# PE waits that guard PSUM bank reuse in the query/key projection of `diff_project`

A Trainium2 kernel in raw Bass, reviewed for correctness before it was run.

## The reference

~~~python
import numpy as np
import jax
import jax.numpy as jnp
def _softmax(x, axis=-1):
    return jax.nn.softmax(x, axis=axis)
def _gelu(x):
    return jax.nn.gelu(x, approximate=True)
def _silu(x):
    return jax.nn.silu(x)
def _sigmoid(x):
    return jax.nn.sigmoid(x)
def _layernorm(x, axis=-1, eps=1e-05):
    m = jnp.mean(x, axis=axis, keepdims=True)
    v = jnp.var(x, axis=axis, keepdims=True)
    return (x - m) / jnp.sqrt(v + eps)
def _scatter_add(tgt, idx, src, axis=0):
    return tgt.at[idx].add(src)
def _segment_sum(src, seg, n):
    return jax.ops.segment_sum(src, seg, n)
kernel_name = 'mk_hybrid_d1_jaxref_r4_cda042'
def setup_inputs(seed: int=0):
    np.random.seed(seed)
    _w = jnp.asarray
    def _L0_attn_a_setup():
        import jax, jax.numpy as jnp
        import numpy as np
        NUM_HEADS = 16
        HIDDEN = 256
        HEAD_DIM = HIDDEN // NUM_HEADS
        GROUP_SIZE = 64
        def _attention(q, k, v, head_dim):
            scores = jnp.einsum('bghqd,bghkd->bghqk', q, k) / head_dim ** 0.5
            w = jax.nn.softmax(scores, axis=-1)
            return jnp.einsum('bghqk,bghkd->bghqd', w, v)
        key = jax.random.key(seed)
        k1, k2, k3 = jax.random.split(key, 3)
        hidden_states = jax.random.normal(k1, (2, 2048, HIDDEN), dtype=jnp.float32)
        w_qkv = jax.random.normal(k2, (3 * HIDDEN, HIDDEN), dtype=jnp.float32) * 0.02
        b_qkv = jax.random.normal(k3, (3 * HIDDEN,), dtype=jnp.float32) * 0.02
        return {'hidden_states': hidden_states, 'w_qkv': w_qkv, 'b_qkv': b_qkv}
    _L0_attn_a_in = _L0_attn_a_setup()
    def _L0_attn_b_setup():
        import jax, jax.numpy as jnp
        import numpy as np
        import math
        EMBED_DIM = 256
        NUM_HEADS = 16
        NUM_KV_HEADS = 16
        DEPTH = 12
        HEAD_DIM = EMBED_DIM // NUM_HEADS // 2
        LAMBDA_INIT = 0.8 - 0.6 * math.exp(-0.3 * DEPTH)
        EPS = 1e-05
        THETA = 0.0001
        def rope(q):
            b, s, h, d = q.shape
            pos = jnp.arange(s, dtype=jnp.float32)[:, None]
            freq = 1.0 / THETA ** (2.0 * jnp.arange(d // 2, dtype=jnp.float32) / d)
            ang = pos * freq
            cos = jnp.cos(ang)[None, :, None, :].astype(q.dtype)
            sin = jnp.sin(ang)[None, :, None, :].astype(q.dtype)
            qr = q.reshape(b, s, h, d // 2, 2)
            q0, q1 = (qr[..., 0], qr[..., 1])
            out = jnp.stack([q0 * cos - q1 * sin, q0 * sin + q1 * cos], axis=-1)
            return out.reshape(q.shape)
        key = jax.random.key(seed)
        ks = jax.random.split(key, 10)
        d = EMBED_DIM
        sd = 1.0 / math.sqrt(d)
        return {'x': jax.random.normal(ks[0], (1, 512, d), dtype=jnp.float32), 'Wq': jax.random.normal(ks[1], (d, d), dtype=jnp.float32) * sd, 'Wk': jax.random.normal(ks[2], (d, d), dtype=jnp.float32) * sd, 'Wv': jax.random.normal(ks[3], (d, d), dtype=jnp.float32) * sd, 'Wo': jax.random.normal(ks[4], (d, d), dtype=jnp.float32) * sd, 'lambda_q1': jax.random.normal(ks[5], (HEAD_DIM,), dtype=jnp.float32) * 0.1, 'lambda_k1': jax.random.normal(ks[6], (HEAD_DIM,), dtype=jnp.float32) * 0.1, 'lambda_q2': jax.random.normal(ks[7], (HEAD_DIM,), dtype=jnp.float32) * 0.1, 'lambda_k2': jax.random.normal(ks[8], (HEAD_DIM,), dtype=jnp.float32) * 0.1, 'subln_g': jnp.ones((2 * HEAD_DIM,), dtype=jnp.float32)}
    _L0_attn_b_in = _L0_attn_b_setup()
    def _L0_ffn_setup():
        import jax, jax.numpy as jnp
        import numpy as np
        B, S, DIM = (4, 1024, 256)
        BASE_COUPLING = 0.1
        NUM_CYCLES = 3
        def _gelu(x):
            return jax.nn.gelu(x, approximate=False)
        def _coupling_net(h, w1, b1, w2, b2, w3, b3, w4, b4):
            h = _gelu(h @ w1 + b1)
            h = _gelu(h @ w2 + b2)
            h = _gelu(h @ w3 + b3)
            return jax.nn.sigmoid(h @ w4 + b4)
        def _global_net(h, w1, b1, w2, b2, w3, b3):
            h = _gelu(h @ w1 + b1)
            h = _gelu(h @ w2 + b2)
            return jax.nn.sigmoid(h @ w3 + b3)
        def _twist(x):
            o_r, o_i, p_r, p_i = jnp.split(x, 4, axis=-1)
            return jnp.concatenate([p_r, -p_i, -o_r, o_i], axis=-1)
        key = jax.random.key(seed)
        ks = jax.random.split(key, 9)
        d = DIM
        def w(k, fan_in, fan_out):
            return jax.random.normal(k, (fan_in, fan_out), dtype=jnp.float32) / np.sqrt(fan_in).astype(np.float32)
        inp = {'x': jax.random.normal(ks[0], (B, S, d), dtype=jnp.float32)}
        cn_dims = [(d, d), (d, d // 2), (d // 2, d // 4), (d // 4, 1)]
        for i, (a, b) in enumerate(cn_dims):
            inp[f'cn_w{i + 1}'] = w(ks[1 + i], a, b)
            inp[f'cn_b{i + 1}'] = jnp.zeros((b,), dtype=jnp.float32)
        gc_dims = [(d, d // 2), (d // 2, d // 4), (d // 4, 1)]
        for i, (a, b) in enumerate(gc_dims):
            inp[f'gc_w{i + 1}'] = w(ks[5 + i], a, b)
            inp[f'gc_b{i + 1}'] = jnp.zeros((b,), dtype=jnp.float32)
        inp['adaptive_range'] = jnp.full((1,), 0.2, dtype=jnp.float32)
        return inp
    _L0_ffn_in = _L0_ffn_setup()
    _d = {'L0_attn_a_hidden_states': _L0_attn_a_in['hidden_states'], 'L0_attn_a_w_qkv': _L0_attn_a_in['w_qkv'], 'L0_attn_a_b_qkv': _L0_attn_a_in['b_qkv'], 'L0_attn_b_Wq': _L0_attn_b_in['Wq'], 'L0_attn_b_Wk': _L0_attn_b_in['Wk'], 'L0_attn_b_Wv': _L0_attn_b_in['Wv'], 'L0_attn_b_Wo': _L0_attn_b_in['Wo'], 'L0_attn_b_lambda_q1': _L0_attn_b_in['lambda_q1'], 'L0_attn_b_lambda_k1': _L0_attn_b_in['lambda_k1'], 'L0_attn_b_lambda_q2': _L0_attn_b_in['lambda_q2'], 'L0_attn_b_lambda_k2': _L0_attn_b_in['lambda_k2'], 'L0_attn_b_subln_g': _L0_attn_b_in['subln_g'], 'L0_ffn_cn_w1': _L0_ffn_in['cn_w1'], 'L0_ffn_cn_b1': _L0_ffn_in['cn_b1'], 'L0_ffn_cn_w2': _L0_ffn_in['cn_w2'], 'L0_ffn_cn_b2': _L0_ffn_in['cn_b2'], 'L0_ffn_cn_w3': _L0_ffn_in['cn_w3'], 'L0_ffn_cn_b3': _L0_ffn_in['cn_b3'], 'L0_ffn_cn_w4': _L0_ffn_in['cn_w4'], 'L0_ffn_cn_b4': _L0_ffn_in['cn_b4'], 'L0_ffn_gc_w1': _L0_ffn_in['gc_w1'], 'L0_ffn_gc_b1': _L0_ffn_in['gc_b1'], 'L0_ffn_gc_w2': _L0_ffn_in['gc_w2'], 'L0_ffn_gc_b2': _L0_ffn_in['gc_b2'], 'L0_ffn_gc_w3': _L0_ffn_in['gc_w3'], 'L0_ffn_gc_b3': _L0_ffn_in['gc_b3'], 'L0_ffn_adaptive_range': _L0_ffn_in['adaptive_range']}
    _x0 = _d['L0_attn_a_hidden_states']
    _d['L0_attn_a_hidden_states'] = jax.random.normal(jax.random.fold_in(jax.random.key(seed), 1), (16, 1024, 256), dtype=_x0.dtype)
    del _x0
    return _d
def reference(L0_attn_a_hidden_states, L0_attn_a_w_qkv, L0_attn_a_b_qkv, L0_attn_b_Wq, L0_attn_b_Wk, L0_attn_b_Wv, L0_attn_b_Wo, L0_attn_b_lambda_q1, L0_attn_b_lambda_k1, L0_attn_b_lambda_q2, L0_attn_b_lambda_k2, L0_attn_b_subln_g, L0_ffn_cn_w1, L0_ffn_cn_b1, L0_ffn_cn_w2, L0_ffn_cn_b2, L0_ffn_cn_w3, L0_ffn_cn_b3, L0_ffn_cn_w4, L0_ffn_cn_b4, L0_ffn_gc_w1, L0_ffn_gc_b1, L0_ffn_gc_w2, L0_ffn_gc_b2, L0_ffn_gc_w3, L0_ffn_gc_b3, L0_ffn_adaptive_range):
    def _L0_attn_a_ref(hidden_states, w_qkv, b_qkv):
        import jax, jax.numpy as jnp
        import numpy as np
        NUM_HEADS = 16
        HIDDEN = 256
        HEAD_DIM = HIDDEN // NUM_HEADS
        GROUP_SIZE = 64
        def _attention(q, k, v, head_dim):
            scores = jnp.einsum('bghqd,bghkd->bghqk', q, k) / head_dim ** 0.5
            w = jax.nn.softmax(scores, axis=-1)
            return jnp.einsum('bghqk,bghkd->bghqd', w, v)
        b, n, _ = hidden_states.shape
        h, d, G = (NUM_HEADS, HEAD_DIM, GROUP_SIZE)
        ng = n // G
        half = G // 2
        qkv = hidden_states @ w_qkv.T + b_qkv
        qkv = qkv.reshape(b, n, 3, h, d).transpose(2, 0, 3, 1, 4)
        q, k, v = (qkv[0], qkv[1], qkv[2])
        def grp(x):
            return x.reshape(b, h, ng, G, d).transpose(0, 2, 1, 3, 4)
        q, k, v = (grp(q), grp(k), grp(v))
        q1, q2 = (q[:, :, :, :half], q[:, :, :, half:])
        k1, k2 = (k[:, :, :, :half], k[:, :, :, half:])
        v1, v2 = (v[:, :, :, :half], v[:, :, :, half:])
        q2 = jnp.roll(q2, -half, axis=2)
        k2 = jnp.roll(k2, -half, axis=2)
        v2 = jnp.roll(v2, -half, axis=2)
        out1 = _attention(q1, k1, v1, d)
        out2 = _attention(q2, k2, v2, d)
        out = jnp.concatenate([out1, out2], axis=3)
        out = jnp.concatenate([out[:, :, :, :half], jnp.roll(out[:, :, :, half:], half, axis=2)], axis=3)
        out = out.transpose(0, 2, 1, 3, 4).reshape(b, n, h * d)
        return out
    def _L0_attn_b_ref(x, Wq, Wk, Wv, Wo, lambda_q1, lambda_k1, lambda_q2, lambda_k2, subln_g):
        import jax, jax.numpy as jnp
        import numpy as np
        import math
        EMBED_DIM = 256
        NUM_HEADS = 16
        NUM_KV_HEADS = 16
        DEPTH = 12
        HEAD_DIM = EMBED_DIM // NUM_HEADS // 2
        LAMBDA_INIT = 0.8 - 0.6 * math.exp(-0.3 * DEPTH)
        EPS = 1e-05
        THETA = 0.0001
        def rope(q):
            b, s, h, d = q.shape
            pos = jnp.arange(s, dtype=jnp.float32)[:, None]
            freq = 1.0 / THETA ** (2.0 * jnp.arange(d // 2, dtype=jnp.float32) / d)
            ang = pos * freq
            cos = jnp.cos(ang)[None, :, None, :].astype(q.dtype)
            sin = jnp.sin(ang)[None, :, None, :].astype(q.dtype)
            qr = q.reshape(b, s, h, d // 2, 2)
            q0, q1 = (qr[..., 0], qr[..., 1])
            out = jnp.stack([q0 * cos - q1 * sin, q0 * sin + q1 * cos], axis=-1)
            return out.reshape(q.shape)
        b, s, d = x.shape
        H, hd = (NUM_HEADS, HEAD_DIM)
        scaling = hd ** (-0.5)
        q = (x @ Wq).reshape(b, s, 2 * H, hd)
        k = (x @ Wk).reshape(b, s, 2 * NUM_KV_HEADS, hd)
        v = (x @ Wv).reshape(b, s, NUM_KV_HEADS, 2 * hd)
        q = rope(q).transpose(0, 2, 1, 3) * scaling
        k = rope(k).transpose(0, 2, 1, 3)
        v = v.transpose(0, 2, 1, 3)
        scores = jnp.einsum('bhqd,bhkd->bhqk', q, k)
        probs = jax.nn.softmax(scores.astype(jnp.float32), axis=-1).astype(scores.dtype)
        lam1 = jnp.exp(jnp.sum(lambda_q1 * lambda_k1))
        lam2 = jnp.exp(jnp.sum(lambda_q2 * lambda_k2))
        lam = (lam1 - lam2 + LAMBDA_INIT).astype(q.dtype)
        probs = probs.reshape(b, H, 2, s, s)
        w = probs[:, :, 0] - lam * probs[:, :, 1]
        attn = jnp.einsum('bhqk,bhkd->bhqd', w, v)
        rms = jax.lax.rsqrt(jnp.mean(attn * attn, axis=-1, keepdims=True) + EPS)
        attn = attn * rms * subln_g
        attn = attn * (1.0 - LAMBDA_INIT)
        attn = attn.transpose(0, 2, 1, 3).reshape(b, s, H * 2 * hd)
        return attn @ Wo
    def _L0_ffn_ref(x, cn_w1, cn_b1, cn_w2, cn_b2, cn_w3, cn_b3, cn_w4, cn_b4, gc_w1, gc_b1, gc_w2, gc_b2, gc_w3, gc_b3, adaptive_range):
        import jax, jax.numpy as jnp
        import numpy as np
        B, S, DIM = (4, 1024, 256)
        BASE_COUPLING = 0.1
        NUM_CYCLES = 3
        def _gelu(x):
            return jax.nn.gelu(x, approximate=False)
        def _coupling_net(h, w1, b1, w2, b2, w3, b3, w4, b4):
            h = _gelu(h @ w1 + b1)
            h = _gelu(h @ w2 + b2)
            h = _gelu(h @ w3 + b3)
            return jax.nn.sigmoid(h @ w4 + b4)
        def _global_net(h, w1, b1, w2, b2, w3, b3):
            h = _gelu(h @ w1 + b1)
            h = _gelu(h @ w2 + b2)
            return jax.nn.sigmoid(h @ w3 + b3)
        def _twist(x):
            o_r, o_i, p_r, p_i = jnp.split(x, 4, axis=-1)
            return jnp.concatenate([p_r, -p_i, -o_r, o_i], axis=-1)
        global_context = x.mean(axis=1, keepdims=True)
        gf = _global_net(global_context, gc_w1, gc_b1, gc_w2, gc_b2, gc_w3, gc_b3)
        out = x
        for _ in range(NUM_CYCLES):
            tf = _coupling_net(out, cn_w1, cn_b1, cn_w2, cn_b2, cn_w3, cn_b3, cn_w4, cn_b4)
            combined = 0.7 * gf + 0.3 * tf
            coupling = BASE_COUPLING + adaptive_range * (combined - 0.5) * 2.0
            out = out + coupling * _twist(out)
        return out
    x = L0_attn_a_hidden_states
    x = x + _L0_attn_a_ref(_layernorm(x, axis=-1), L0_attn_a_w_qkv, L0_attn_a_b_qkv)
    x = x + _L0_ffn_ref(_layernorm(x, axis=-1), L0_ffn_cn_w1, L0_ffn_cn_b1, L0_ffn_cn_w2, L0_ffn_cn_b2, L0_ffn_cn_w3, L0_ffn_cn_b3, L0_ffn_cn_w4, L0_ffn_cn_b4, L0_ffn_gc_w1, L0_ffn_gc_b1, L0_ffn_gc_w2, L0_ffn_gc_b2, L0_ffn_gc_w3, L0_ffn_gc_b3, L0_ffn_adaptive_range)
    x = x + _L0_attn_b_ref(_layernorm(x, axis=-1), L0_attn_b_Wq, L0_attn_b_Wk, L0_attn_b_Wv, L0_attn_b_Wo, L0_attn_b_lambda_q1, L0_attn_b_lambda_k1, L0_attn_b_lambda_q2, L0_attn_b_lambda_k2, L0_attn_b_subln_g)
    x = x + _L0_ffn_ref(_layernorm(x, axis=-1), L0_ffn_cn_w1, L0_ffn_cn_b1, L0_ffn_cn_w2, L0_ffn_cn_b2, L0_ffn_cn_w3, L0_ffn_cn_b3, L0_ffn_cn_w4, L0_ffn_cn_b4, L0_ffn_gc_w1, L0_ffn_gc_b1, L0_ffn_gc_w2, L0_ffn_gc_b2, L0_ffn_gc_w3, L0_ffn_gc_b3, L0_ffn_adaptive_range)
    return x
_drawn_inputs = setup_inputs
def setup_inputs(seed=0):
    import zlib
    import numpy as np
    out = dict(_drawn_inputs(seed))
    spreads = {'L0_attn_b_subln_g': (1.0, 0.6),
     'L0_ffn_cn_b1': (0.0, 0.8),
     'L0_ffn_cn_b2': (0.0, 2.0),
     'L0_ffn_cn_b3': (0.0, 2.0),
     'L0_ffn_gc_b1': (0.0, 0.8),
     'L0_ffn_gc_b2': (0.0, 0.8)}
    factors = {'L0_attn_b_lambda_q1': 8.0,
     'L0_attn_b_lambda_k1': 8.0,
     'L0_attn_b_lambda_q2': 8.0,
     'L0_attn_b_lambda_k2': 8.0,
     'L0_ffn_cn_w1': 4.473,
     'L0_ffn_cn_w2': 4.64,
     'L0_ffn_cn_w3': 3.668,
     'L0_ffn_cn_w4': 4.193,
     'L0_ffn_gc_w1': 8.0,
     'L0_ffn_gc_w2': 8.0,
     'L0_ffn_gc_w3': 3.593}
    for name, (base, spread) in spreads.items():
        noise = np.random.default_rng([zlib.crc32(name.encode()), seed]).standard_normal(out[name].shape)
        drawn = base * np.exp(spread * noise) if base else spread * noise
        out[name] = jnp.asarray(drawn.astype(out[name].dtype))
    for name, factor in factors.items():
        out[name] = (out[name] * factor).astype(out[name].dtype)
    return out
~~~

## The kernel before

This version failed with a data race:

~~~text
PsumBankConflict: PSUM bank conflict (core 0): PE WRITE(ps) and the earlier DVE READ(ps) both use PSUM bank 0, partitions 0-31, and nothing orders them: the earlier instruction is DVE instruction #406 and engine PE is only synchronized with DVE instructions through #405. Two engines may not access one 2048-byte PSUM bank within the same 32-partition quadrant at the same time, reads included and whether or not their bytes overlap (here partitions 0-127 on DVE and 0-127 on PE): the bank is one single-ported RAM per partition and the hardware does not arbitrate. On trn2 the NEFF runs to completion and NRT reports TRAINIUM_NC_ERROR_TYPE_PSUM_COLLISION (NRT_EXEC_COMPLETED_WITH_ERR, code 1004), a colliding read can return corrupted data and a colliding Activation or DVE write is mostly dropped; measured for every pairing of a PE write, an Activation read or write and a DVE read or write in one block, clean across quadrants and across banks. Order the two with a semaphore wait, or put them on different banks. (neuron-cc's scheduler fences such pairs, in a pass concourse does not run; Tile serializes the accesses to each PSUM bank.)
Prior Instruction I-2457 : DVE TensorTensor wait:S[dp_pj]>=1 out=[dt.float32@work_set+2048:[[17408, 128], [1, 1024]]] in=[dt.float32@ps_set:[[4096, 128], [1, 1024]], dt.float32@sinT_set:[[1024, 128], [1, 1024]]] op=AluOpType.mult  update:S[dp_rm]++1
[cut]
~~~

Parts that the change does not touch are left out, as marked.

~~~python
from contextlib import ExitStack
import concourse.bass as bass
from concourse import mybir
F32 = mybir.dt.float32
BF16 = mybir.dt.bfloat16
ALU = mybir.AluOpType
ACT = mybir.ActivationFunctionType
AX = mybir.AxisListType
P = 128
N, D = 1024, 256
T = N // P
C = D // P
HALF = 512
NB = N // HALF
EPS = 1e-5
LB = 32
LH = 16
LD = D // LH
LC = LH // C
RB = N // LD
DH = 32
DD = 8
DP = DD // 2
VH = DH // 2
VW = 32
G = 4
PS = 3
NG = DH // G
SLOTS = 3
PARTS = 3
Q_ROWS = [(0, 0, 1), (1, 0, 1), (2, 0, 2), (4, 1, 2)]
K_ROWS = [(0, 0, 3), (3, 0, 2), (5, 0, 1)]
KQ = 6 * DD
KM = KQ + PARTS
ROWS = 64
PB = 2
TT = PB * T
CH = PB * NB
LAMBDA_INIT = 0.8 - 0.6 * 2.718281828459045 ** (-0.3 * 12)
def build(nc, a, out, scratch, rows):
    B = a["x"].shape[0]
    PAIRS = B // PB
    with ExitStack() as ctx:
        def sb(name, shape, dt=F32):
            return ctx.enter_context(nc.sbuf_tensor(name, shape, dt))
        sems = []
        def sem(name):
            s = ctx.enter_context(nc.semaphore(name))
            sems.append(s)
            return s
        ps = ctx.enter_context(nc.psum_tensor("ps", [P, 8, HALF], F32))
# ... lines 52 to 228 left out
        def local_attention():
# ... lines 230 to 233 left out
            PT = [low[:, 2 * N * i:2 * N * (i + 1)].rearrange("p (h n) -> p h n", h=LH) for i in range(2)]
# ... lines 235 to 245 left out
            VB = 4
            KV = (2, 3, 0, 1)
            VR = T // 2
# ... lines 249 to 252 left out
            BLK = P // LB
            REGROUP = T + 3
# ... lines 255 to 459 left out
        def ffn(tag, q=None):
            CYCLES = 3
# ... lines 462 to 485 left out
            GROUPS = ((0, 1), (2, 3))
# ... lines 487 to 553 left out
                        act.wait_ge(s_g, 1)
                        act.activation(ga, ps[:, 7, 0:2], ACT.Gelu, bias=c1[:, 0:1], scale=1.0 / N).then_inc(s_ga, 1)
                        act.wait_ge(s_g, 2)
                        act.activation(gb, ps[0:64, 7, 2:4], ACT.Gelu, bias=c2[:, 0:1]).then_inc(s_ga, 1)
                        act.wait_ge(s_g, 3)
                        act.activation(gt, ps[:, 7, 4:6], ACT.Tanh, bias=hc3[:, 0:1], scale=0.5).then_inc(s_ga, 1)
                    def inner(i, group):
                        for n in group:
                            act.wait_ge(s_l2, CH * i + n + 1)
                            act.activation(a2[n], ps[:, 2 * n, :], ACT.Gelu, bias=b2[:, 0:1]).then_inc(s_a2, 1)
                        for n in group:
                            act.wait_ge(s_l3, CH * i + n + 1)
                            act.activation(a3[n], ps[0:64, 2 * n + 1, :], ACT.Gelu, bias=b3[:, 0:1]).then_inc(s_a3, 1)
                    def coupling(i, group):
                        for n in group:
                            act.wait_ge(s_l4, CH * i + n + 1)
                            act.activation(cr[i][n], ps[:, 2 * n, :], ACT.Tanh, bias=hb4[:, 0:1],
                                           scale=0.5).then_inc(s_th, 1)
                            if i == 0 and n == 0:
                                act.wait_ge(s_bs, 1)
                            act.wait_ge(s_th, CH * i + n + 1)
                            act.activation(cr[i][n], cr[i][n], ACT.Identity, bias=base[:, n // NB:n // NB + 1],
                                           scale=k3[:, 0:1]).then_inc(s_cr, 1)
                    def again(i, group):
                        for n in group:
                            act.wait_ge(s_pre, CH * i + n + 1)
                            for m in range(C):
                                act.activation(a1[n][:, m, :], pre[n][:, m, :], ACT.Gelu,
                                               bias=b1[:, m:m + 1]).then_inc(s_a1, 1)
                    def last(group):
                        for n in group:
                            act.wait_ge(s_col, n + 1)
                            act.activation(tz[:, 4 * n:4 * n + 4], ps[:, 2 * n + 1, 0:4], ACT.Tanh, bias=hb4[:, 0:1],
                                           scale=0.5).then_inc(s_tz, 1)
                    def scaled(b):
                        act.wait_ge(s_f, b + 1)
                        for t in range(0, T, 2):
                            act.activation(ah[:, T * b + t, :], h[:, T * b + t, :], ACT.Identity,
                                           scale=f5[b][:, t:t + 1]).then_inc(s_ah, 1)
                    A, Bg = GROUPS
                    for n in range(CH):
                        layer1(n)
                        if n == CH - 2:
                            pass
                    global_net()
                    for i in range(CYCLES - 1):
                        inner(i, A)
                        if i:
                            again(i - 1, Bg)
                        coupling(i, A)
                        inner(i, Bg)
                        again(i, A)
                        coupling(i, Bg)
                    i = CYCLES - 1
                    inner(i, A)
                    again(i - 1, Bg)
                    last(A)
                    inner(i, Bg)
                    scaled(0)
                    last(Bg)
                    scaled(1)
                @block.vector
                def _(v):
                    done = [0]
                    def link(ins):
                        done[0] += 1
                        ins.then_inc(s_v, 1)
                        v.wait_ge(s_v, done[0])
                    def rows_of(ap):
                        return ap[:, None, :].to_broadcast([P, C, HALF])
                    def couple(i, n):
                        v.wait_ge(s_cr, CH * i + n + 1)
                        if i:
                            v.wait_ge(s_y, n + 1)
                            v.wait_ge(s_a1, C * (CH + n + 1))
                        v.tensor_tensor(tmp[n], V[n], rows_of(cr[i][n]), ALU.mult).then_inc(s_tm, 1)
                        v.wait_ge(s_tm, CH * i + n + 1)
                        v.tensor_tensor(pre[n], (pre if i else U)[n], tmp[n], ALU.add).then_inc(s_pre, 1)
                    def turned(n):
                        v.wait_ge(s_q, n + 1)
                        v.tensor_tensor(V[n], V[n], U[n], ALU.subtract).then_inc(s_y, 1)
                    def factors(b):
                        ck1, ck2, ck3 = (ck[:, b, i, :] for i in range(CYCLES))
                        v.wait_ge(s_ck[b], 16 * (CYCLES - 1))
                        link(v.tensor_tensor(f1[b], ck1, ck2, ALU.mult))
                        link(v.tensor_scalar(f2[b], f1[b], -1.0, 1.0, ALU.mult, ALU.add))
                        link(v.tensor_tensor(f3[b], ck1, ck2, ALU.add))
                        v.wait_ge(s_tz, NB * (b + 1))
                        link(v.tensor_scalar(ck3, tz[:, T * b:T * (b + 1)], k3[:, 0:1], base[:, b:b + 1],
                                             ALU.mult, ALU.add))
                        v.tensor_tensor(f4[b], f3[b], ck3, ALU.mult).then_inc(s_v, 1)
                        done[0] += 1
                        link(v.tensor_tensor(f6[b], f2[b], ck3, ALU.mult))
                        v.tensor_tensor(f5[b], f2[b], f4[b], ALU.subtract).then_inc(s_f, 1)
                        link(v.tensor_tensor(f7[b], f6[b], f3[b], ALU.add))
                        link(v.tensor_scalar(f8[b], f7[b], -1.0, None, ALU.mult))
                        v.wait_ge(s_f, b + 1)
                    def blocks(y, t):
                        return y[:, t, :].rearrange("p (k q) -> p k q", k=4)
                    def add_twisted(b, t):
                        tt = T * b + t
                        hk, xk = blocks(h, tt), blocks(x, tt)
                        v.scalar_tensor_tensor(out=xk[:, 0:4:3, :], in0=hk[:, 2:0:-1, :], scalar=f7[b][:, t:t + 1],
                                               in1=xk[:, 0:4:3, :], op0=ALU.mult, op1=ALU.add).then_inc(s_p, 1)
                        v.scalar_tensor_tensor(out=xk[:, 1:3, :], in0=hk[:, 3::-3, :], scalar=f8[b][:, t:t + 1],
                                               in1=xk[:, 1:3, :], op0=ALU.mult, op1=ALU.add).then_inc(s_p, 1)
                        if t % 2:
                            v.wait_ge(s_p, 2 * tt + 2)
                            v.scalar_tensor_tensor(out=x[:, tt, :], in0=h[:, tt, :], scalar=f5[b][:, t:t + 1],
                                                   in1=x[:, tt, :], op0=ALU.mult, op1=ALU.add).then_inc(s_xo, 1)
                    def statistics(b):
                        for t in range(T * b, T * (b + 1)):
                            v.wait_ge((s_xt, s_xo)[t % 2], t // 2 + 1)
                            v.bn_stats(st[:, t, :], x[:, t, :])
                    def keep(n):
                        for m in range(C):
                            v.wait_ge(s_l1, 2 * C * n + C + m + 1)
                            v.tensor_copy(V[n][:, m, :], ps[:, 4 * (n % 2) + 2 + m, :]).then_inc(s_ev, 1)
                    for b in range(PB):
                        v.tensor_reduce(gm[:, :, b], hT[:, b, :, :], AX.X, ALU.add).then_inc(s_gm, 1)
                    for n in range(CH):
                        if n == CH - 1:
                            v.wait_ge(s_ga, 3)
                            link(v.tensor_tensor(gk, gt, k7[:, 0:1].to_broadcast([P, PB]), ALU.mult))
                            v.tensor_scalar(base, gk, 0.1, None, ALU.add).then_inc(s_bs, 1)
                        keep(n)
                    v.wait_ge(s_bs, 1)
                    v.wait_ge(s_ev, C * CH)
                    v.wait_ge(s_eu, C * CH)
                    for n in range(CH):
                        couple(0, n)
                    turned(0)
                    turned(1)
                    couple(1, 0)
                    couple(1, 1)
                    turned(2)
                    turned(3)
                    couple(1, 2)
                    couple(1, 3)
                    if q is not None:
                        v.wait_ge(s_in, 16)
                        for t in range(TT):
                            v.bn_stats(st[:, t, :], xin[:, t, :])
                    for b in range(PB):
                        factors(b)
                        for t in range(T):
                            add_twisted(b, t)
                        if q is None:
                            statistics(b)
                @block.gpsimd
                def _(pool):
                    for n in range(CH):
                        pool.wait_ge(s_pre, n + 1)
                        pool.tensor_tensor(U[n], U[n], cr[0][n][:, None, :].to_broadcast([P, C, HALF]),
                                           ALU.mult).then_inc(s_q, 1)
                    for t in range(0, TT, 2):
                        pool.wait_ge(s_ah, t // 2 + 1)
                        pool.wait_ge(s_p, 2 * t + 2)
                        pool.tensor_tensor(x[:, t, :], x[:, t, :], ah[:, t, :], ALU.add).then_inc(s_xt, 1)
                @block.sync
                def _(sp):
                    if q is not None:
                        sp.dma_start(xin[:, :, :], tokens(a["x"], (q + 1) % PAIRS, 0, TT)).then_inc(s_in, 16)
                    for i in range(CYCLES - 1):
                        for b in range(PB):
                            k = PB * i + b
                            sp.wait_ge(s_cr, CH * i + NB * (b + 1))
                            r0 = HALF * (CH * i + NB * b)
                            sp.dma_start(rows[i, b:b + 1, :], low[0:1, r0:r0 + N]).then_inc(s_rw, 16)
                            sp.wait_ge(s_rw, 16 * (k + 1))
                            sp.dma_start(ck[:, b, i, :], rows[i, b, :].rearrange("(t p) -> p t", p=P),
                                         allow_slow_non_contiguous=True).then_inc(s_ck[b], 16)
                    if q is not None:
                        for t in range(0, TT, 2):
                            sp.wait_ge(s_xt, t // 2 + 1)
                            sp.wait_ge(s_xo, t // 2 + 1)
                            sp.dma_start(tokens(out, q, t, t + 2), x[:, t:t + 2, :]).then_inc(s_out, 16)
                        sp.wait_ge(s_in, 16)
                        sp.wait_ge(s_out, 16 * TT // 2)
                    for b in range(PB):
                        sp.wait_ge(s_ck[b], 16 * (CYCLES - 1))
        def diff_project():
            UNITS = PB * 2
            room = [[work[:, (6 * i + k) * N:(6 * i + k + 1) * N] for k in range(6)] for i in range(2)]
            product = [r[0:4] for r in room]
            turned = [(r[0], r[2]) for r in room]
            rest = [r[4:6] for r in room]
            part = [y.bitcast(BF16).rearrange("p (c a n) -> p c a n", c=2, a=PARTS)
                    for y in (work[:, 12 * N:12 * N + PARTS * N], hh[:, 0:PARTS * N])]
            s_pj, s_rm, s_vj, s_ve, s_vz = sem("dp_pj"), sem("dp_rm"), sem("dp_vj"), sem("dp_ve"), sem("dp_vz")
            s_ra, s_c1, s_r1, s_c2, s_c3, s_wr = ([sem(f"dp_{n}{c}") for c in range(2)]
                                                 for n in ("ra", "c1", "r1", "c2", "c3", "wr"))
            BY_POOL = (0, 2)
            with nc.Block() as block:
                @block.tensor
                def _(pe):
                    def projected(i):
                        b, w = i // 2, (wq, wk)[i % 2]
                        for m in range(C):
                            if i >= 2:
                                pe.wait_ge(s_rm, 4 * (i - 2) + 2 * (m + 1))
                            for n in range(NB):
                                for c in range(C):
                                    mm = pe.matmul(ps[:, 4 * (i % 2) + m * NB + n, :], w[:, c, m * P:(m + 1) * P],
                                                   hT[:, b, c, half(n)], start=c == 0, stop=c == C - 1)
                            mm.then_inc(s_pj, 1)
                    def valued(b):
                        pe.wait_ge(s_rm, 4 * (UNITS - 1 + b))
                        for t in range(T):
                            for c in range(C):
                                mm = pe.matmul(ps[:, 4 * b + t // 2, (t % 2) * D:(t % 2 + 1) * D],
                                               hT[:, b, c, t * P:(t + 1) * P],
                                               wv[:, c, :], start=c == 0, stop=c == C - 1)
                            mm.then_inc(s_vj, 1)
                    for i in range(UNITS):
                        projected(i)
                    for b in range(PB):
                        valued(b)
                def rotated(eng, i, c):
                    eng.wait_ge(s_rm, 4 * i + 4)
                    eng.tensor_tensor(turned[i % 2][c], product[i % 2][2 * c], product[i % 2][2 * c + 1],
                                      ALU.subtract if c == 0 else ALU.add).then_inc(s_ra[c], 1)
                def remainder(eng, i, c):
                    eng.wait_ge(s_c1[c], i + 1)
                    eng.tensor_tensor(rest[i % 2][c], turned[i % 2][c], part[i % 2][:, c, 0, :],
                                      ALU.subtract).then_inc(s_r1[c], 1)
                def last_part(eng, i, c):
                    eng.wait_ge(s_c2[c], i + 1)
                    eng.tensor_tensor(part[i % 2][:, c, 2, :], rest[i % 2][c], part[i % 2][:, c, 1, :],
                                      ALU.subtract).then_inc(s_c3[c], 1)
                @block.vector
                def _(v):
                    def multiply(i):
                        if i >= 2:
                            for c in range(2):
                                v.wait_ge(s_c3[c], i - 1)
                        for k, (m, tab) in enumerate(((0, cosT), (1, sinT), (0, sinT), (1, cosT))):
                            v.wait_ge(s_pj, C * i + m + 1)
                            bank = 4 * (i % 2) + NB * m
                            v.tensor_tensor(product[i % 2][k],
                                            ps[:, bank:bank + NB, :].rearrange("p b n -> p (b n)"), tab[:, :],
                                            ALU.mult).then_inc(s_rm, 1)
                    for i in range(UNITS + 1):
                        if i < UNITS:
                            multiply(i)
                            rotated(v, i, 0)
                            if i not in BY_POOL:
                                rotated(v, i, 1)
                            remainder(v, i, 0)
                            last_part(v, i, 0)
                @block.gpsimd
                def _(pool):
                    pool.memset(vbuf[:, :], 0.0).then_inc(s_vz, 1)
                    pool.wait_ge(s_vz, 1)
                    pool.memset(vp[:, :, :, :, LD:LD + 1], 1.0).then_inc(s_vz, 1)
                    for i in range(UNITS):
                        if i in BY_POOL:
                            rotated(pool, i, 1)
                        remainder(pool, i, 1)
                        last_part(pool, i, 1)
                @block.scalar
                def _(act):
                    def kept(b):
                        act.wait_ge(s_vz, 2)
                        for t in range(0, T, 2):
                            act.wait_ge(s_vj, T * b + t + 2)
                            act.copy(vp[:, b, t:t + 2, :, 0:LD],
                                     ps[:, 4 * b + t // 2, :].rearrange("p (t h d) -> p t h d", t=2, h=VH))
                    for i in range(UNITS):
                        for c in range(2):
                            act.wait_ge(s_ra[c], i + 1)
                            if i >= 2:
                                act.wait_ge(s_wr[c], 16 * (i - 1))
                            act.copy(part[i % 2][:, c, 0, :], turned[i % 2][c]).then_inc(s_c1[c], 1)
                        for c in range(2):
                            act.wait_ge(s_r1[c], i + 1)
                            act.copy(part[i % 2][:, c, 1, :], rest[i % 2][c]).then_inc(s_c2[c], 1)
                    for b in range(PB):
                        kept(b)
                @block.sync
                def _(sp):
                    for i in range(UNITS):
                        b, u = i // 2, i % 2
                        for c in range(2):
                            sp.wait_ge(s_c3[c], i + 1)
                            sp.dma_start(scratch[b, u, :, c, :, :].rearrange("a r n -> r a n"),
                                         part[i % 2][:, c, :, :]).then_inc(s_wr[c], 16)
                    for c in range(2):
                        sp.wait_ge(s_wr[c], 16 * UNITS)
        nonloop = len(sems)
        s_tp, s_rz, s_nm, s_at, s_sq = (sem(f"do_{n}") for n in ("tp", "rz", "nm", "at", "sq"))
        s_ss, s_sv, s_pw, s_an = (sem(f"do_{n}") for n in ("ss", "sv", "pw", "an"))
        oT = hh[:, :].rearrange("p (g n) -> p g n", g=NG)
        HV = VH // 2
        taken = [PS * G * HALF]
        def place(size):
            taken[0] += size
            return work[:, taken[0] - size:taken[0]]
        attended = place(PB * T * D).rearrange("p (b t d) -> p b t d", b=PB, t=T)
        aT = place(PB * T * D).rearrange("p (b c n) -> p b c n", b=PB, c=C)
        nrm = [place(2 * P).rearrange("p (k d) -> p k d", d=LD) for _ in range(2)]
        diff = [place(P).rearrange("p (v d) -> p v d", d=LD) for _ in range(3)]
        sq = [place(P).rearrange("p (v d) -> p v d", d=LD) for _ in range(2)]
        rz = place(2 * T * DH // 2).rearrange("p (j k) -> p j k", j=2 * T)
        ss, sv, rr = (place(2 * T * HV).rearrange("p (j v) -> p j v", j=2 * T) for _ in range(3))
        raw = [place(DH // 2 * (LD + 1)).rearrange("p (k w) -> p k w", w=LD + 1) for _ in range(2)]
        enrm = place(2 * P).rearrange("p (k d) -> p k d", d=LD)
        elam, ediff, esq = (place(P).rearrange("p (v d) -> p v d", d=LD) for _ in range(3))
        esv, err = (place(HV) for _ in range(2))
        erz = place(DH // 2)
        def output_bank(j):
            return j % 2
        def turned_heads(pe, bank, j):
            g0, t = NG // 2 * (j // T), j % T
            for g in range(g0, g0 + NG // 2):
                mm = pe.transpose(ps[:, bank, (g - g0) * P:(g - g0 + 1) * P],
                                  oT[:, g, t * P:(t + 1) * P], ident[:, :])
            return mm
        def turn_output(pe, j):
            if j % T >= 2:
                pe.wait_ge(s_nm, j - 1)
            turned_heads(pe, output_bank(j), j).then_inc(s_tp, 1)
        def combine(v, j):
            v.wait_ge(s_tp, j + 1)
            src = ps[:, output_bank(j), :].rearrange("p (k w) -> p k w", w=VW)
            v.reciprocal(rz[:, j, :], src[:, :, LD]).then_inc(s_rz, 1)
            v.wait_ge(s_rz, j + 1)
            v.tensor_tensor(nrm[j % 2], src[:, :, 0:LD], rz[:, j, :][:, :, None].to_broadcast([P, DH // 2, LD]),
                            ALU.mult).then_inc(s_nm, 1)
            v.wait_ge(s_nm, j + 1)
            if j >= 3:
                v.wait_ge(s_sq, j - 2)
                v.wait_ge(s_an, j - 2)
            pair = nrm[j % 2].rearrange("p (v c) d -> p v c d", c=2)
            v.scalar_tensor_tensor(out=diff[j % 3], in0=pair[:, :, 1, :], scalar=nlam[:, 0:1],
                                   in1=pair[:, :, 0, :], op0=ALU.mult, op1=ALU.add).then_inc(s_at, 1)
        def square(pool, j):
            pool.wait_ge(s_at, j + 1)
            if j >= 2:
                pool.wait_ge(s_ss, j - 1)
            pool.tensor_tensor(sq[j % 2], diff[j % 3], diff[j % 3], ALU.mult).then_inc(s_sq, 1)
        def mean_square(v, j):
            v.wait_ge(s_sq, j + 1)
            v.tensor_reduce(ss[:, j, :], sq[j % 2], AX.X, ALU.add).then_inc(s_ss, 1)
            v.wait_ge(s_ss, j + 1)
            v.tensor_scalar(sv[:, j, :], ss[:, j, :], 1.0 / LD, EPS, ALU.mult, ALU.add).then_inc(s_sv, 1)
        def inverse_root(pool, j):
            pool.wait_ge(s_sv, j + 1)
            pool.tensor_tensor(rr[:, j, :], sv[:, j, :], nhalf[:, 0:HV], ALU.pow).then_inc(s_pw, 1)
        def heads_of(b, t, c):
            return attended[:, b, t, c * P:(c + 1) * P].rearrange("p (v d) -> p v d", d=LD)
        def normalise(v, j):
            t, c = j % T, j // T
            v.wait_ge(s_pw, j + 1)
            v.tensor_tensor(heads_of(1, t, c), diff[j % 3],
                            rr[:, j, :][:, :, None].to_broadcast([P, HV, LD]), ALU.mult).then_inc(s_an, 1)
        def diff_attention():
            prob = work[:, 0:PS * G * HALF].rearrange("p (s g n) -> p s g n", s=PS, g=G)
            s_op = [sem(f"da_op{i}") for i in range(SLOTS)]
            s_md = [sem(f"da_md{i}") for i in range(SLOTS)]
            s_ms = sem("da_ms")
            s_mr = sem("da_mr")
            s_mc = sem("da_mc")
            s_mt, s_mts = sem("da_mt"), sem("da_mts")
            s_sc, s_ex, s_pv, s_oe = sem("da_sc"), sem("da_ex"), sem("da_pv"), sem("da_oe")
            s_ch = sem("da_ch")
            DMAS = 2 * (len(Q_ROWS) + len(K_ROWS))
            STEPS = G * T
            GROUPS = PB * NG
            LAST = GROUPS * STEPS
            AHEAD = STEPS + 7
            TURN = 3
            CLOCK = range(-AHEAD, LAST + G + 2)
            CUTS = 5
            LINKS = 12
            EB, OB = (4, 5, 6), 7
            HEADS = (0, 2, 1, 3)
            HQ = HALF // 2
            ALONE = LAST - AHEAD + 4
            EARLY = [STEPS * g + o for g in range(NG // 2, NG // 2 + NG) for o in (6, 15)]
            scale = DD ** -0.5
            def max_tile(m):
                g, t, hl = m // STEPS, m % STEPS // G, HEADS[2 * (m % 2) + m % G // 2]
                return g, t, hl // 2, ROWS * (hl % 2)
            def exp_tile(k):
                u, hl = k // G, HEADS[k % G]
                return u, u // (NB * T), u // T % NB, u % T, hl
            def turns_until(e):
                return sum(1 for s in EARLY if s <= e)
            def slot_of(k):
                return k + turns_until(k // NB)
            def turn_slot(j):
                return NB * EARLY[j] + j
            def max_bank(m):
                return 2 * (m % 2)
            def output_step(e):
                j = e - ALONE
                return j // 4 if j % 4 == 0 and 0 <= j < 4 * T else None
            def turn_at(g):
                m = STEPS * (g + 1) + TURN
                return m, ps[0:PARTS * G * T, max_bank(m), 0:P // 2].bitcast(BF16)
# ... lines 955 to 1254 left out
def kernel(**inputs):
# ... lines 1256 to 1275 left out
    arrays = {
# ... lines 1277 to 1288 left out
        "rng": every(z[F + "adaptive_range"]), "gain": column(np.tile(z[Bb + "subln_g"], VH)),
# ... lines 1290 to 1299 left out
    for name, v in arrays.items():
        v = np.ascontiguousarray(v)
        ins["in_" + name] = v
        aps[name] = nc.dram_tensor("in_" + name, v.shape, mybir.dt.from_np(v.dtype), kind="ExternalInput").ap()
    shape = arrays["x"].shape
    out = nc.dram_tensor("out_0", shape, F32, kind="ExternalOutput").ap()
    scratch = nc.dram_tensor("scratch", (PB, 2, PARTS, 2, P, N), BF16, kind="Internal").ap()
    rows = nc.dram_tensor("rows", (2, PB, N), F32, kind="Internal").ap()
# ... lines 1308 to 1311 left out
~~~

## The change

`diff_project` computes Q and K projections for two batches in four units that alternate between PSUM banks 0-3 and 4-7, while VectorE multiplies each unit by the rotary tables. The change restates when TensorE may overwrite a bank pair from two units earlier. The threshold now follows VectorE's multiply order (m = 0, 1, 0, 1), so each half is released after its own last reader. TensorE can still refill the first half while the last multiply of the older unit runs.

~~~diff
--- before.py
+++ after.py
@@ -750,9 +750,9 @@
                     def projected(i):
                         b, w = i // 2, (wq, wk)[i % 2]
                         for m in range(C):
                             if i >= 2:
-                                pe.wait_ge(s_rm, 4 * (i - 2) + 2 * (m + 1))
+                                pe.wait_ge(s_rm, 4 * (i - 2) + 3 + m)
                             for n in range(NB):
                                 for c in range(C):
                                     mm = pe.matmul(ps[:, 4 * (i % 2) + m * NB + n, :], w[:, c, m * P:(m + 1) * P],
                                                    hT[:, b, c, half(n)], start=c == 0, stop=c == C - 1)
~~~

## The check

The check is the build for the chip, then a run in the instruction-level simulator with its race detector on. The run must end, and the outputs must be finite and agree with the reference within bounds. The ways it can end:

A. it passes
B. a data race: two accesses to the same memory (SBUF, PSUM or DRAM) that nothing orders, a PSUM bank conflict among them
C. a semaphore race: a wait that different increments can meet, or an increment or clear that is not ordered with a wait and can change what the wait sees
D. deadlock or hang: instructions wait on each other for ever, whether the build finds the cycle, the simulator stops, or the run times out
E. NaN or inf turns up in an output or on the way
F. wrong values: finite, but they differ from the reference by more than the check allows
G. a read of memory that was never written or still holds another tile's data, or an access out of bounds
H. the build refuses the kernel: no space, an operand or instruction that the hardware rules do not allow, or a check of the builder such as low-precision accumulation
I. the chip stops the program with an error

## The review, before the run

**PSUM banks in `projected`.** Unit i writes banks `4 * (i % 2) + m * NB + n`, so m=0 owns banks 0-1 (or 4-5) and m=1 owns 2-3 (or 6-7). `multiply` reads them in the order `((0, cosT), (1, sinT), (0, sinT), (1, cosT))` and increments `s_rm` once per multiply.

The last read of m=0 is therefore the third multiply and the last read of m=1 is the fourth. The new threshold `4 * (i - 2) + 3 + m` gives 3 and 4 for i=2, and 7 and 8 for i=3, exactly those reads. The old m=0 threshold was 2, which left the third multiply (VectorE #406 in the report) uncovered. The m=1 threshold has not changed.

Only VectorE increments `s_rm`, and it does so in program order, so the count identifies the reads. While the fourth multiply of unit 0 reads banks 2-3, TensorE may write banks 0-1. The Trainium skill's PSUM page calls different banks safe.

**`valued`.** `4 * (UNITS - 1 + b)` is 12 for b=0 and 16 for b=1. Banks 0-3 are last read by unit 2 (multiplies 9 to 12) and banks 4-7 by unit 3 (13 to 16). Both are covered. ScalarE's `kept` waits for `T * b + t + 2`, so both halves of a bank are finished before it reads. The second `start` in that bank clears only flags of a group already complete.

**`s_pj`.** There is one increment per (i, m), and the waits `C * i + m + 1` match. There is no cycle: TensorE's wait for unit i needs only multiplies of unit i-2, whose projections were issued earlier.

**`work` rooms.** `multiply(i)` waits for `s_c3[c] >= i - 1` for both c, so every reader of unit i-2's r0 to r5 has finished through the chain `s_ra`, `s_c1`, `s_r1`, `s_c2`, `s_c3`. `rotated` waits for all four products before it writes in place over r0 or r2. The signs and tables agree with the rotation in the reference.

**`s_ra[1]` has two incrementers.** GpSimd increments it for units 0 and 2, VectorE for 1 and 3. VectorE's unit-1 increment follows `last_part(v, 0, 0)`. That needs `s_c2[0]`, which ScalarE raises only after passing its unit-0 wait on `s_ra[1]`. GpSimd's unit-2 increment needs `s_rm >= 12`, which by the same chain follows ScalarE's unit-1 wait. Unit 3 works like unit 1. No wait can be met by the wrong increment.

**`part` buffers and `s_wr[c]`.** This place deserves the least trust. ScalarE overwrites `part[i % 2]` after `act.wait_ge(s_wr[c], 16 * (i - 1))`. At i=2 the threshold is 16, but SP may already have issued unit 1's DMA on the same semaphore without waiting for unit 0's. The Trainium skill's DMA page warns that two DMAs in flight on one semaphore can fill a count together.

In time the margin is wide. Unit 1's DMA is issued only after a second full pass of four 1024-element multiplies plus the splitting chain, while unit 0's moves 128 x 3 x 2 KiB = 768 KiB, a few microseconds. Both go through SP's queue with the same shape. If the detector treats such a queue as unordered, it would object here, at a point later than the reported fault. The change does not touch this code.

**Scratch and block end.** Each (b, u, c) has its own slice, and SP waits for `16 * UNITS` on both semaphores before the block ends.

**Numerics.** The change moves only a wait, so no value, shape or dtype changes.

**Unseen code.** The earlier run stopped inside `diff_project`, so in that run attention and the second FFN came after the stop. In the visible tail, `turn_output` waits for `s_nm >= j - 1`, which matches its two banks. The inside of `diff_attention` is not shown, and some risk of a later race remains there.

Chances: A 0.74, B 0.10, C 0.07, D 0.02, E 0.01, F 0.03, G 0.01, H 0.01, I 0.01.

Forecast: A

## The result

The version failed with a semaphore race.

~~~text
SemaphoreRace: Activation (I-2561) waits for semaphore $193 dp_wr0 >= 16, which can be met by SP (I-2600) (incremented it to 16) and also by SP (I-2604) (incremented it to 32): on hardware the wait may pass after either.
~~~

## The repair

A later version passed the same check. Against the failing version:

~~~diff
--- before.py
+++ after.py
@@ -817,35 +817,35 @@
                         act.wait_ge(s_vz, 2)
                         for t in range(0, T, 2):
                             act.wait_ge(s_vj, T * b + t + 2)
                             act.copy(vp[:, b, t:t + 2, :, 0:LD],
                                      ps[:, 4 * b + t // 2, :].rearrange("p (t h d) -> p t h d", t=2, h=VH))
                     for i in range(UNITS):
                         for c in range(2):
                             act.wait_ge(s_ra[c], i + 1)
                             if i >= 2:
-                                act.wait_ge(s_wr[c], 16 * (i - 1))
+                                act.wait_ge(s_wr[i % 2], 16 * 2 * (i // 2))
                             act.copy(part[i % 2][:, c, 0, :], turned[i % 2][c]).then_inc(s_c1[c], 1)
                         for c in range(2):
                             act.wait_ge(s_r1[c], i + 1)
                             act.copy(part[i % 2][:, c, 1, :], rest[i % 2][c]).then_inc(s_c2[c], 1)
                     for b in range(PB):
                         kept(b)
                 @block.sync
                 def _(sp):
                     for i in range(UNITS):
                         b, u = i // 2, i % 2
                         for c in range(2):
                             sp.wait_ge(s_c3[c], i + 1)
                             sp.dma_start(scratch[b, u, :, c, :, :].rearrange("a r n -> r a n"),
-                                         part[i % 2][:, c, :, :]).then_inc(s_wr[c], 16)
-                    for c in range(2):
-                        sp.wait_ge(s_wr[c], 16 * UNITS)
+                                         part[i % 2][:, c, :, :]).then_inc(s_wr[i % 2], 16)
+                    for i in range(2):
+                        sp.wait_ge(s_wr[i], 16 * UNITS)
         nonloop = len(sems)
         s_tp, s_rz, s_nm, s_at, s_sq = (sem(f"do_{n}") for n in ("tp", "rz", "nm", "at", "sq"))
         s_ss, s_sv, s_pw, s_an = (sem(f"do_{n}") for n in ("ss", "sv", "pw", "an"))
         oT = hh[:, :].rearrange("p (g n) -> p g n", g=NG)
         HV = VH // 2
         taken = [PS * G * HALF]
         def place(size):
             taken[0] += size
             return work[:, taken[0] - size:taken[0]]
~~~

## Which parts matter

Each of these was run through the same check:

- only the part of the repair at lines 826 to 826 (from `act.wait_ge(s_wr[c], 16 * (i - 1))`) of the failing version: failed with a semaphore race, as before
- only the part of the repair at lines 840 to 842 (from `part[i % 2][:, c, :, :]).then_inc(s_wr[c], 16)`) of the failing version: failed with a semaphore race, as before

## Why

**The fault.** SP increments one semaphore per half c: `part[i % 2][:, c, :, :]).then_inc(s_wr[c], 16)`. ScalarE waits for the share of the first i - 1 units in that running count: `act.wait_ge(s_wr[c], 16 * (i - 1))`. The count says how many increments have arrived, not which DMA sent them.

**The arithmetic.** The message names `dp_wr0 >= 16`. The semaphore is c=0, and 16 is `16 * (i - 1)` at i=2. ScalarE is about to overwrite `part[0]`, which unit 0's DMA reads. The c=0 DMA of unit 0 takes the count to 16 and that of unit 1 takes it to 32. Those are the two totals the tool prints for I-2600 and I-2604. The instruction numbers agree: each unit has two waits and two DMAs on SP, so the same c recurs four instructions later.

**Why both can be in flight.** Between unit 0's DMAs and unit 1's c=0 DMA, SP waits only for `s_c3[0] >= 2`. VectorE raises that in unit 1's `last_part`, after `s_c2[0] >= 2`, and ScalarE raises this in its trip i=1. ScalarE then reaches trip i=2. No line makes SP wait for unit 0's DMA before it issues unit 1's, so increments of both can arrive before ScalarE's wait passes. The Trainium skill's DMA page states the mechanism: a DMA's engines add to the semaphore separately, so early completions of a later DMA can fill an earlier one's count.

The same holds one trip later by the code. At i=3 the wait is for 32, and unit 2's DMA on that semaphore (count 48) needs ScalarE to go no further than trip i=2.

**The repair.** Two lines cure it together.

- Line 840 gives each parity of `part` its own semaphore, `s_wr[i % 2]`. Unit 0's two DMAs bring `s_wr[0]` to 32.
- Line 826 waits for `16 * 2 * (i // 2)`, which is 32 at i=2 and i=3. That is the full total of everything that can have been issued on that semaphore. Unit 2's DMAs need `s_c3[c] >= 3`, which follows `s_c2[c] >= 3`, which ScalarE raises only after passing both i=2 waits. Units 1 and 3 work the same way on `s_wr[1]`.

This is real ordering: both DMAs that read the buffer have finished before ScalarE overwrites it.

Lines 841 and 842 only rename the loop variable. The threshold is 64 in both versions: four units of 16 before, and two units times two halves of 16 after.

**The partial runs.** Each half alone still failed with a semaphore race; the message text of those runs is not printed. The code gives a reason for each.

- With line 826 alone, the wait at i=3 is `s_wr[1] >= 32`, while SP still counts by c. Unit 1's c=1 DMA makes 32, and unit 2's c=1 DMA may already be in flight towards 48.
- With lines 840 to 842 alone, the wait at i=2, c=0 is `s_wr[0] >= 16`. Unit 0's c=0 and c=1 DMAs both increment that semaphore, to 16 and 32 in either order.

**The changed line in `projected`.** It is not the cause. The repair leaves `4 * (i - 2) + 3 + m` as it is and the later version passes, so it also settles the earlier bank conflict. The earlier run stopped at that conflict, which does not show whether the semaphore race would have been reported next; the `s_wr` code was the same in both versions.

## On a chip

It could do harm: if one DMA engine lags by a unit's share while others finish unit 1, `s_wr[0]` reaches 16 early, ScalarE can overwrite `part[0]` while unit 0's DMA still reads it, and wrong parts can reach `scratch`. The Trainium skill's DMA page reports stale data on trn2 from such a shared semaphore; this kernel on a chip is not run, and the gap that the review estimated between the two DMAs, which nothing here measured, may make the event rare.

## The review in hindsight

The review found the cause and forecast another letter. It called `part` and `s_wr[c]` the place that deserves the least trust, gave the threshold 16 at i=2, named unit 1's DMA on the same semaphore and cited the warning, then gave C only 0.07.

The step that went wrong is "In time the margin is wide", with "Both go through SP's queue with the same shape" as support. A duration orders nothing, and the DMA page says completion is not FIFO per issuing engine. "The change does not touch this code" was no comfort either, since the earlier run had stopped at a different fault.

For `s_ra[1]` the review asked whether the second incrementer could act before the wait had passed, and closed it by a chain of waits. The same question for `s_wr[0]` has a plain answer in the code: SP's only wait before unit 1's DMA is `sp.wait_ge(s_c3[c], i + 1)`, which ScalarE's trip i=1 makes possible, and nothing ties it to the completion of unit 0's DMA. That shows two possible incrementers before any run.

## What to carry to other kernels

For every wait on a DMA semaphore, list the DMAs that can have been issued on it before the wait passes; unless those past the threshold are issued only after the counted ones have completed, a threshold below the full total of the list can be met by the wrong one. Give each reused buffer its own semaphore and make the next DMA on it depend on the wait having passed. Change increment and threshold together: here either one alone still raced. Do not close such a doubt with a time estimate or with the order of the issuing queue, and after one reported fault is fixed, review the untouched code that follows it.
